# A change to a kernel

A Trainium2 kernel in raw Bass. Each change is traced through the code before it is run; then its result is given, and at the end why.

## The inputs

From the reference program:

~~~python
kernel_name = 'mk_flamingo_gated_d1_seqx_r8_426a03'
~~~

The reference program's inputs, by name, type and shape:

~~~text
x: float32 [8, 128, 128]
ctx_1024: float32 [8, 128, 128]
fside_Bx1xSxS2_0: float32 [8, 1, 128, 128]
g_xattn: float32 [1]
g_ffn: float32 [1]
L0_xattn_Wq: float32 [1024, 128]
L0_xattn_Wk: float32 [1024, 128]
L0_xattn_Wv: float32 [1024, 128]
L0_xattn_Wo: float32 [128, 1024]
L0_ffn_shared_gate: float32 [256, 128]
L0_ffn_shared_up: float32 [256, 128]
L0_ffn_shared_down: float32 [128, 256]
L0_ffn_gate_w: float32 [8, 128, 256]
L0_ffn_up_w: float32 [8, 128, 256]
L0_ffn_down_w: float32 [8, 256, 128]
L0_ffn_router_w: float32 [8, 128]
L0_ffn_routing_bias: float32 [8]
~~~

## The kernel

This version passes the check below. Parts that the changes do not touch are left out, as marked.

~~~python
from contextlib import ExitStack
from itertools import islice
import concourse.bass as bass
from concourse import mybir
ALU = mybir.AluOpType
ACT = mybir.ActivationFunctionType
F32 = mybir.dt.float32
F32R = mybir.dt.float32r
I32 = mybir.dt.int32
AX = mybir.AxisListType.X
P = 128
B = 8
HEADS = 16
DK = 64
INNER = HEADS * DK
CHUNKS = INNER // P
PAIRS = B // 2
GROUPS = 2 * B
E_ROUTED = 8
EXPERTS = E_ROUTED + 1
I_FFN = 256
EPS = 1e-5
HUGE = 3.0e38
PROJ_USES = 6
XT_USES = 2
LN2_STEPS = 10
SEED = float(0x5EF759DF - (1 << 30))
NEWTON = 3
WARM_UP = 3
def build(nc, x, ctxT, mask, wqT, wkT, wvT, woT, gu, down, routerT, rows, ident, out):
    with ExitStack() as stack:
        def sb(name, shape, dt=F32):
            return stack.enter_context(nc.sbuf_tensor(name, shape, dt))
        def bank(name):
            return stack.enter_context(nc.psum_tensor(name, [P, 512], F32))
        def sem(name):
            return stack.enter_context(nc.semaphore(name))
# ... lines 38 to 40 left out
        tanh_g = sb("tanh_g", [P, 2])
# ... lines 42 to 45 left out
        router_sb = sb("router_sb", [P, E_ROUTED])
# ... lines 47 to 49 left out
        x_sb = sb("x_sb", [P, B, P])
# ... lines 51 to 71 left out
        xn2T = sb("xn2T", [P, B * P])
        xn2T_hi, xn2T_lo = sb("xn2T_hi", [P, B * P], F32R), sb("xn2T_lo", [P, B * P], F32R)
# ... lines 74 to 76 left out
        down_sb = [sb(f"down{i}", [P, 2, P]) for i in range(2)]
        silu_sb = sb("silu_sb", [P, 2, 512])
        h_sb = sb("h_sb", [P, 2, 2, 512])
# ... lines 80 to 82 left out
        w_all = sb("w_all", [P, EXPERTS, B])
        w_col = [sb(f"w_col{i}", [P, B]) for i in range(2)]
        s_bank = [bank("s_even"), bank("s_odd")]
        pt_bank = [bank("pt0"), bank("pt1")]
        proj_bank = {"q": bank("proj_q"), "k": bank("proj_k")}
        o_bank = bank("o_bank")
        misc = bank("misc")
        g_bank, u_bank = [s_bank[0], pt_bank[0]], [s_bank[1], pt_bank[1]]
        d_bank = [proj_bank["q"], proj_bank["k"]]
        in_x0, in_x, in_ctx0, in_ctx = sem("in_x0"), sem("in_x"), sem("in_ctx0"), sem("in_ctx")
        in_w = {n: [sem(f"in_w{n}0"), sem(f"in_w{n}1")] for n in "qkv"}
        in_wo, in_ident, in_rows, in_router = sem("in_wo"), sem("in_ident"), sem("in_rows"), sem("in_router")
        in_mask = [sem("in_mask0"), sem("in_mask1")]
        in_gu = [sem("in_gu0"), sem("in_gu1")]
        in_down = [sem("in_down0"), sem("in_down1")]
        out_sem = sem("out_sem")
        tanh_ready = sem("tanh_ready")
        whi_ready = {n: sem(f"w{n}hi_ready") for n in "qkv"}
        wlo_ready = {n: [sem(f"w{n}lo_ready{i}") for i in range(2)] for n in "qkv"}
# ... lines 102 to 105 left out
        xn2_ready = sem("xn2_ready")
        xthi_ready = sem("xthi_ready")
        cvhi_ready, cvlo_ready = sem("cvhi_ready"), sem("cvlo_ready")
        misc_done, misc_free = sem("misc_done"), sem("misc_free")
        warm_ready = sem("warm_ready")
        q_done, q_free = sem("q_done"), sem("q_free")
        k_done, k_free = sem("k_done"), sem("k_free")
        s_done, ttr_done = sem("s_done"), sem("ttr_done")
        exp_done, rinv_ready, norm_done = sem("exp_done"), sem("rinv_ready"), sem("norm_done")
        t_done = sem("t_done")
        pt0_free, pt1_free = sem("pt0_free"), sem("pt1_free")
        o_done, ot_ready = sem("o_done"), sem("ot_ready")
        xn2t_ready, xn2hi_ready = sem("xn2t_ready"), sem("xn2hi_ready")
        carrier_ready = sem("carrier_ready")
        guhi_ready, gulo_ready = sem("guhi_ready"), sem("gulo_ready")
        gu_done, silu_done, h_done = sem("gu_done"), sem("silu_done"), sem("h_done")
        d_done, acc_done = sem("d_done"), sem("acc_done")
        wcol_ready = sem("wcol_ready")
        r_done, z_ready, ez_ready = sem("r_done"), sem("z_ready"), sem("ez_ready")
        route_step, shared_ready = sem("route_step"), sem("shared_ready")
        block = stack.enter_context(nc.Block())
        @block.sync
        def _(sp):
            def load_w(name, src, half):
                cols = slice(half * 512, (half + 1) * 512)
                sp.dma_start(w_raw[name][:, cols], src[:, cols]).then_inc(in_w[name][half], 16)
            load_w("k", wkT, 0)
            sp.dma_start(ctx_sb[:, 0:2 * P], ctxT[:, 0:2 * P]).then_inc(in_ctx0, 16)
            sp.dma_start(x_sb[:, 0:2, :], x[:, 0:2, :]).then_inc(in_x0, 16)
            load_w("k", wkT, 1)
            load_w("q", wqT, 0)
            load_w("q", wqT, 1)
            sp.dma_start(x_sb[:, 2:B, :], x[:, 2:B, :]).then_inc(in_x, 16)
            sp.dma_start(mask_sb[0][:], mask[0]).then_inc(in_mask[0], 16)
            load_w("v", wvT, 0)
            load_w("v", wvT, 1)
            sp.dma_start(ctx_sb[:, 2 * P:], ctxT[:, 2 * P:]).then_inc(in_ctx, 16)
            sp.dma_start(mask_sb[1][:], mask[1]).then_inc(in_mask[1], 16)
            sp.dma_start(wo_sb[:], woT).then_inc(in_wo, 16)
            sp.dma_start(router_sb[:], routerT).then_inc(in_router, 16)
            for e in range(2):
                sp.dma_start(gu_raw[e][:], gu[e]).then_inc(in_gu[e], 16)
                sp.dma_start(down_sb[e][:], down[e]).then_inc(in_down[e], 16)
            with sp.Fori(1, PAIRS) as p:
                for i in range(2):
                    sp.wait_ge(ttr_done, HEADS * (2 * p + i - 1))
                    sp.dma_start(mask_sb[i][:], mask[bass.ds(2 * p + i, 1)].rearrange("o q k -> (o q) k")).then_inc(in_mask[i], 16)
            def load_expert(e, i):
                sp.wait_ge(gulo_ready, e - 1)
                sp.dma_start(gu_raw[i][:], gu[bass.ds(e, 1)].rearrange("o h i -> (o h) i")).then_inc(in_gu[i], 16)
                sp.wait_ge(d_done, 2 * (e - 1))
                sp.dma_start(down_sb[i][:], down[bass.ds(e, 1)].rearrange("o i c h -> (o i) c h")).then_inc(in_down[i], 16)
            with sp.Fori(1, EXPERTS // 2) as q:
                load_expert(2 * q, 0)
                load_expert(2 * q + 1, 1)
            load_expert(EXPERTS - 1, 0)
            for half in range(2):
                sp.wait_ge(acc_done, 2 * (EXPERTS - 1) + half + 1)
                tiles = slice(half * B // 2, (half + 1) * B // 2)
                sp.dma_start(out[:, tiles, :], x_sb[:, tiles, :]).then_inc(out_sem, 16)
            sp.wait_ge(out_sem, 32)
        @block.tensor
        def _(pe):
            def three_pass(dst, a_hi, a_lo, b_hi, b_lo):
                pe.matmul(dst, a_hi, b_hi, start=True, stop=False)
                pe.matmul(dst, a_lo, b_hi, start=False, stop=False)
                return pe.matmul(dst, a_hi, b_lo, start=False, stop=True)
            def xn_transposes(batches, bank):
                for i, b in enumerate(batches):
                    mm = pe.transpose(bank[:, i * P:(i + 1) * P], xn[:, b, :], ident_sb[:])
                mm.then_inc(misc_done, 1)
            def project_unit(name, cols, u, at, done):
                hi, lo = (xT_hi, xT_lo) if name == "q" else (ck_hi, ck_lo)
                for c in (2 * u, 2 * u + 1):
                    w = slice(c * P, (c + 1) * P)
                    mm = three_pass(at[:, (c % 2) * 2 * P:(c % 2 + 1) * 2 * P], w_hi[name][:, w], w_lo[name][:, w],
                                    hi[:, cols], lo[:, cols])
                mm.then_inc(done, 1)
            def project(pair, u, name):
                free, done = (q_free, q_done) if name == "q" else (k_free, k_done)
                pe.wait_ge(free, PROJ_USES * pair + u)
                project_unit(name, bass.ds(pair * 2 * P, 2 * P), u, proj_bank[name], done)
            def project_v(pair, i):
                tok = slice(i * P, (i + 1) * P)
                pe.wait_ge(cvlo_ready, pair + 1)
                for half, (name, free, done) in enumerate((("q", q_free, q_done), ("k", k_free, k_done))):
                    pe.wait_ge(free, PROJ_USES * pair + 4 + i)
                    cols = slice(half * 512, (half + 1) * 512)
                    three_pass(proj_bank[name][:], cv_hi[:, tok], cv_lo[:, tok], w_hi["v"][:, cols],
                               w_lo["v"][:, cols]).then_inc(done, 1)
            def scores(g, pair, r, units=None):
                i, half = r // 2, r % 2
                q_units, k_units = units or (2 * half + 2, 2 * half + 2)
                pe.wait_ge(q_free, PROJ_USES * pair + q_units)
                pe.wait_ge(k_free, PROJ_USES * pair + k_units)
                if not (isinstance(g, int) and g == 0):
                    pe.wait_ge(ttr_done, 8 * g)
                for j in range(4):
                    for odd in range(2):
                        rows = slice(DK * odd, DK * (odd + 1))
                        mm = pe.matmul(s_bank[odd][:, j * P:(j + 1) * P], qT[rows, 4 * half + j, i * P:(i + 1) * P],
                                       kT[rows, 4 * half + j, i * P:(i + 1) * P], start=True, stop=True)
                mm.then_inc(s_done, 1)
            def transposes(g, r):
                for u, free in enumerate((pt0_free, pt1_free)):
                    pe.wait_ge(norm_done, 2 * g + u + 1)
                    if not (isinstance(g, int) and g == 0):
                        pe.wait_ge(free, g)
                    for j in range(4):
                        mm = pe.transpose(pt_bank[u][:, j * P:(j + 1) * P], probs[:, r, 4 * u + j, :], ident_sb[:])
                    mm.then_inc(t_done, 1)
            def values(g, pair, r):
                i, half = r // 2, r % 2
                pe.wait_ge(q_free, PROJ_USES * pair + 5 + i)
                pe.wait_ge(k_free, PROJ_USES * pair + 5 + i)
                pe.wait_ge(pt0_free, g + 1)
                pe.wait_ge(pt1_free, g + 1)
                if not (isinstance(g, int) and g == 0):
                    pe.wait_ge(ot_ready, g)
                for j in range(4):
                    for odd in range(2):
                        h = 8 * half + 2 * j + odd
                        mm = pe.matmul(o_bank[DK * odd:DK * (odd + 1), j * P:(j + 1) * P],
                                       v_sb[i][:, h * DK:(h + 1) * DK], probsT[:, half, 2 * j + odd, :],
                                       start=True, stop=True)
                mm.then_inc(o_done, 1)
            def out_project(b, use):
                pe.wait_ge(ot_ready, 2 * b + 2)
                pe.wait_ge(misc_free, use)
                for c in range(CHUNKS):
                    mm = pe.matmul(misc[:, 0:P], oT[:, c // 4, c % 4, :], wo_sb[:, c, :],
                                   start=(c == 0), stop=(c == CHUNKS - 1))
                mm.then_inc(misc_done, 1)
            def xn2_transposes(batches, use):
                pe.wait_ge(xn2_ready, batches[-1] + 1)
                pe.wait_ge(misc_free, use)
                xn_transposes(batches, misc)
            pe.wait_ge(warm_ready, 1)
            for _ in range(WARM_UP):
                pe.matmul(misc[:], warm[:, 0:P], warm[:], start=True, stop=True)
            first = slice(0, 2 * P)
            pe.wait_ge(cklo_ready, 1)
            pe.wait_ge(wlo_ready["k"][0], 1)
            project_unit("k", first, 0, proj_bank["k"], k_done)
            project_unit("k", first, 1, proj_bank["q"], q_done)
            pe.wait_ge(in_ident, 16)
            pe.wait_ge(xn_ready, 2)
            xn_transposes(range(2), misc)
            pe.wait_ge(wlo_ready["k"][1], 1)
            pe.wait_ge(k_free, 1)
            project_unit("k", first, 2, proj_bank["k"], k_done)
            pe.wait_ge(wlo_ready["q"][0], 1)
            pe.wait_ge(misc_free, 1)
            pe.wait_ge(q_free, 1)
            project_unit("q", first, 0, proj_bank["q"], q_done)
            pe.wait_ge(k_free, 2)
            project_unit("q", first, 1, proj_bank["k"], k_done)
            pe.wait_ge(q_free, 2)
            project_unit("k", first, 3, proj_bank["q"], q_done)
            pe.wait_ge(wlo_ready["q"][1], 1)
            pe.wait_ge(k_free, 3)
            project_unit("q", first, 2, proj_bank["k"], k_done)
            scores(0, 0, 0, units=(2, 3))
# ... lines 269 to 307 left out
                out_project(2 * p + 1, use + 1)
                scores(g + 6, p + 1, 2)
                project_v(p + 1, 1)
                values(g + 4, p + 1, 0)
            def gate_up(n, i, half, c):
                tok = slice(half * 512, (half + 1) * 512)
                for dst, at in ((g_bank[c], c * P), (u_bank[c], I_FFN + c * P)):
                    mm = three_pass(dst[:], gu_hi[i][:, at:at + P], gu_lo[i][:, at:at + P], xn2T_hi[:, tok], xn2T_lo[:, tok])
                mm.then_inc(gu_done, 1)
            def down_step(j, i, half):
                pe.wait_ge(h_done, 2 * j + 2)
                for t in range(4):
                    for c in range(2):
                        mm = pe.matmul(d_bank[half][:, t * P:(t + 1) * P], h_sb[:, half, c, t * P:(t + 1) * P],
                                       down_sb[i][:, c, :], start=(c == 0), stop=(c == 1))
                mm.then_inc(d_done, 1)
            last = PAIRS - 1
            use = XT_USES + B - 1
            transposes(13, 1)
            scores(15, last, 3)
            values(13, last, 1)
            xn2_transposes(range(4), use)
            transposes(14, 2)
            out_project(B - 2, use + 1)
            values(14, last, 2)
            transposes(15, 3)
            xn2_transposes(range(4, B - 1), use + 2)
            values(15, last, 3)
            pe.wait_ge(gulo_ready, 1)
            pe.wait_ge(ttr_done, 8 * GROUPS)
            gate_up(0, 0, 0, 0)
            out_project(B - 1, use + 3)
            gate_up(1, 0, 0, 1)
            pe.wait_ge(in_down[0], 16)
            down_step(0, 0, 0)
            xn2_transposes(range(B - 1, B), use + 4)
            pe.wait_ge(h_done, 1)
            pe.wait_ge(misc_free, use + 5)
            pe.wait_ge(in_router, 16)
            for t in range(B):
                mm = pe.matmul(misc[:, t * E_ROUTED:(t + 1) * E_ROUTED], xn2T[:, t * P:(t + 1) * P], router_sb[:],
                               start=True, stop=True)
            mm.then_inc(r_done, 1)
            gate_up(2, 0, 1, 0)
            pe.wait_ge(h_done, 2)
            gate_up(3, 0, 1, 1)
            with pe.Fori(0, E_ROUTED // 2) as q:
                for s in range(4):
                    j = 4 * q + 2 + s
                    i = (s // 2 + 1) % 2
                    if s % 2 == 0:
                        pe.wait_ge(gulo_ready, 2 * q + 2 + s // 2)
                    for c in range(2):
                        pe.wait_ge(h_done, 2 * j + c - 1)
                        gate_up(2 * j + c, i, s % 2, c)
                    if s % 2 == 1:
                        pe.wait_ge(in_down[i], 16 * (q + 1 if i else q + 2))
                    pe.wait_ge(acc_done, j - 1)
                    down_step(j - 1, i if s % 2 else 1 - i, 1 - s % 2)
            pe.wait_ge(acc_done, 2 * EXPERTS - 2)
            down_step(2 * EXPERTS - 1, 0, 1)
        @block.scalar
        def _(act):
            act.wait_ge(warm_ready, 1)
            act.activation(act_scratch[:], warm[:, 0:1], ACT.Exp)
            def split_hi(name, half):
                act.wait_ge(in_w[name][half], 16)
                cols = slice(half * 512, (half + 1) * 512)
                act.copy(w_hi[name][:, cols], w_raw[name][:, cols]).then_inc(whi_ready[name], 1)
            def xT_hi_part(n, batches, bank):
                act.wait_ge(misc_done, n)
                act.copy(xT_hi[:, batches[0] * P:(batches[-1] + 1) * P], bank[:, 0:len(batches) * P]).then_inc(xthi_ready, 1)
            def copy_q(pair, u):
                act.wait_ge(q_done, PROJ_USES * pair + u + 1)
                act.copy(qT[:, 2 * u:2 * u + 2, :].rearrange("p c t -> p (c t)"), proj_bank["q"][:]).then_inc(q_free, 1)
            def copy_v(pair, i):
                act.wait_ge(q_done, PROJ_USES * pair + 5 + i)
                act.copy(v_sb[i][:, 0:512], proj_bank["q"][:]).then_inc(q_free, 1)
            def exps(g, r, u):
                for l in range(4 * u, 4 * u + 4):
                    act.wait_ge(ttr_done, 8 * g + l + 1)
                    e = act.activation(probs[:, r, l, :], probs[:, r, l, :], ACT.Exp, bias=negmax[:, r, l:l + 1],
                                       scale=-1.0, accum_out=rowsum[:, r, l:l + 1])
                e.then_inc(exp_done, 1)
            def copy_pt(g, r):
                act.wait_ge(t_done, 2 * g + 1)
                act.copy(probsT[:, r % 2, 0:4, :].rearrange("p h q -> p (h q)"), pt_bank[0][:]).then_inc(pt0_free, 1)
            def copy_xn2T(batches, use):
                act.wait_ge(misc_done, use + 1)
                cols, n = slice(batches[0] * P, (batches[-1] + 1) * P), len(batches) * P
                act.copy(xn2T_hi[:, cols], misc[:, 0:n]).then_inc(xn2hi_ready, 1)
                act.copy(xn2T[:, cols], misc[:, 0:n]).then_inc(xn2t_ready, 1)
            split_hi("k", 0)
            act.wait_ge(in_ctx0, 16)
            act.copy(ck_hi[:, 0:2 * P], ctx_sb[:, 0:2 * P]).then_inc(ckhi_ready, 1)
            split_hi("k", 1)
            split_hi("q", 0)
            split_hi("q", 1)
            def copy_first(dst, u, n):
                act.wait_ge(q_done, n)
                act.copy(dst[:, 2 * u:2 * u + 2, :].rearrange("p c t -> p (c t)"), proj_bank["q"][:]).then_inc(q_free, 1)
            copy_first(kT, 1, 1)
            xT_hi_part(1, range(2), misc)
# ... lines 411 to 413 left out
            copy_first(kT, 3, 3)
            act.wait_ge(in_rows, 16)
            act.activation(tanh_g[:], gates, ACT.Tanh).then_inc(tanh_ready, 1)
            copy_first(qT, 3, 4)
            exps(0, 0, 0)
# ... lines 419 to 445 left out
                copy_pt(g + 4, 0)
                exps(g + 6, 2, 0)
                copy_v(p + 1, 1)
                exps(g + 6, 2, 1)
            def silu(n, c):
                act.wait_ge(gu_done, n + 1)
                act.activation(silu_sb[:, c, :], g_bank[c][:], ACT.Silu).then_inc(silu_done, 1)
            use = XT_USES + B - 1
            copy_pt(13, 1)
            exps(15, 3, 0)
            exps(15, 3, 1)
            copy_xn2T(range(4), use)
            copy_pt(14, 2)
            copy_pt(15, 3)
            copy_xn2T(range(4, B - 1), use + 2)
            silu(0, 0)
            silu(1, 1)
            copy_xn2T(range(B - 1, B), use + 4)
            silu(2, 0)
            silu(3, 1)
            act.wait_ge(z_ready, 1)
            act.activation(ez[:], z[:], ACT.Exp, scale=-1.0).then_inc(ez_ready, 1)
            with act.Fori(0, E_ROUTED // 2) as q:
                for s in range(4):
                    for c in range(2):
                        silu(8 * q + 4 + 2 * s + c, c)
        @block.vector
        def _(dve):
            def carry_wait(column):
                dve.memset(carrier[:, column:column + 1], 0.0)
            def norm1_steps(tiles, n):
                a, b = tiles[0], tiles[-1] + 1
                var, sq, y = half_var[:, a:b], square[:, a:b], rstd[:, a:b]
                for t in tiles:
                    dve.bn_stats(stats[:, t, :], x_sb[:, t, :]).then_inc(ln1_step, 1)
                    yield
                n += b - a
# ... lines 483 to 487 left out
                dve.wait_ge(ln1_step, n)
                dve.tensor_scalar(var, moments[:, a:b, 1], EPS, -0.5, ALU.add, ALU.mult).then_inc(ln1_step, 1)
                yield
                dve.wait_ge(ln1_step, n + 1)
                dve.tensor_scalar(y.bitcast(I32), var.bitcast(I32), -0.5, SEED, ALU.mult, ALU.add).then_inc(ln1_step, 1)
                yield
                n += 2
# ... lines 495 to 510 left out
            def split_lo(name, half):
                dve.wait_ge(whi_ready[name], half + 1)
                cols = slice(half * 512, (half + 1) * 512)
                dve.tensor_tensor(w_lo[name][:, cols], w_raw[name][:, cols], w_hi[name][:, cols].bitcast(F32),
                                  ALU.subtract).then_inc(wlo_ready[name][half], 1)
            def xT_lo_part(n, batches, bank):
                dve.wait_ge(xthi_ready, n)
                cols = slice(batches[0] * P, (batches[-1] + 1) * P)
                dve.tensor_tensor(xT_lo[:, cols], bank[:, 0:len(batches) * P], xT_hi[:, cols].bitcast(F32),
                                  ALU.subtract).then_inc(misc_free, 1)
            def copy_k(pair, u):
                dve.wait_ge(k_done, PROJ_USES * pair + u + 1)
                dve.tensor_copy(kT[:, 2 * u:2 * u + 2, :].rearrange("p c t -> p (c t)"), proj_bank["k"][:]).then_inc(k_free, 1)
            def copy_v(pair, i):
                dve.wait_ge(k_done, PROJ_USES * pair + 5 + i)
                dve.tensor_copy(v_sb[i][:, 512:], proj_bank["k"][:]).then_inc(k_free, 1)
            def mask_max(g, b2, r, between=iter(())):
                dve.wait_ge(s_done, g + 1)
                dve.wait_ge(in_mask[r // 2], 16 * (b2 + 1))
                carry_wait(0)
                for l in range(8):
                    dve.tensor_tensor_reduce(probs[:, r, l, :], s_bank[l % 2][:, (l // 2) * P:(l // 2 + 1) * P],
                                             mask_sb[r // 2][:], -1.0, HUGE, ALU.add, ALU.min,
                                             negmax[:, r, l:l + 1]).then_inc(ttr_done, 1)
                    next(between, None)
            def recips(g, r, quads=(0, 1)):
                for u in quads:
                    dve.wait_ge(exp_done, 2 * g + u + 1)
                    dve.reciprocal(rinv[:, r, 4 * u:4 * u + 4], rowsum[:, r, 4 * u:4 * u + 4]).then_inc(rinv_ready, 1)
            def copy_pt(g, r):
                dve.wait_ge(t_done, 2 * g + 2)
                dve.tensor_copy(probsT[:, r % 2, 4:8, :].rearrange("p h q -> p (h q)"), pt_bank[1][:]).then_inc(pt1_free, 1)
            def copy_o(g, r):
                dve.wait_ge(o_done, g + 1)
                dve.tensor_copy(oT[:, r % 2, :, :].rearrange("p c q -> p (c q)"), o_bank[:]).then_inc(ot_ready, 1)
            def x_of(b):
                return x_sb[:, bass.ds(b, 1), :].rearrange("p o d -> p (o d)")
            def add_attention(b, use):
                dve.wait_ge(misc_done, use + 1)
                dve.scalar_tensor_tensor(x_of(b), misc[:, 0:P], tanh_g[:, 0:1], x_of(b), ALU.mult, ALU.add).then_inc(misc_free, 1)
            def norm2_steps(b, use):
                n = LN2_STEPS * b
                dve.wait_ge(misc_free, use + 1)
                carry_wait(1)
                dve.bn_stats(stats2[:], x_of(b)).then_inc(ln2_step, 1)
                yield
                dve.wait_ge(ln2_step, n + 1)
                carry_wait(1)
                dve.bn_aggr(moments2[:], stats2[:]).then_inc(ln2_step, 1)
                yield
                dve.wait_ge(ln2_step, n + 2)
                dve.tensor_scalar(half_var2[:], moments2[:, 1:2], EPS, -0.5, ALU.add, ALU.mult).then_inc(ln2_step, 1)
                yield
                dve.wait_ge(ln2_step, n + 3)
                dve.tensor_scalar(rstd2[:].bitcast(I32), half_var2[:].bitcast(I32), -0.5, SEED, ALU.mult,
                                  ALU.add).then_inc(ln2_step, 1)
                yield
                for k in range(NEWTON):
                    dve.wait_ge(ln2_step, n + 4 + 2 * k)
                    dve.tensor_scalar(square2[:], rstd2[:], rstd2[:], half_var2[:], ALU.mult, ALU.mult).then_inc(ln2_step, 1)
                    yield
                    dve.wait_ge(ln2_step, n + 5 + 2 * k)
                    dve.scalar_tensor_tensor(rstd2[:], square2[:], 1.5, rstd2[:], ALU.add, ALU.mult).then_inc(ln2_step, 1)
                    yield
                dve.wait_ge(ln2_step, n + LN2_STEPS)
                xn_b = xn[:, bass.ds(b, 1), :].rearrange("p o d -> p (o d)")
                dve.tensor_scalar(xn_b, x_of(b), moments2[:, 0:1], rstd2[:], ALU.subtract, ALU.mult).then_inc(xn2_ready, 1)
                yield
            def run(steps, count):
                for _ in range(count):
                    next(steps, None)
            def finish(steps):
                for _ in steps:
                    pass
            def xn2T_lo_part(n, batches):
                dve.wait_ge(xn2hi_ready, n)
                dve.wait_ge(xn2t_ready, n)
                cols = slice(batches[0] * P, (batches[-1] + 1) * P)
                dve.tensor_tensor(xn2T_lo[:, cols], misc[:, 0:len(batches) * P], xn2T_hi[:, cols].bitcast(F32),
                                  ALU.subtract).then_inc(misc_free, 1)
            def copy_first(dst, u, n):
                dve.wait_ge(k_done, n)
                dve.tensor_copy(dst[:, 2 * u:2 * u + 2, :].rearrange("p c t -> p (c t)"), proj_bank["k"][:]).then_inc(k_free, 1)
            dve.memset(warm[:], 0.0).then_inc(warm_ready, 1)
            split_lo("k", 0)
            dve.wait_ge(ckhi_ready, 1)
            dve.tensor_tensor(ck_lo[:, 0:2 * P], ctx_sb[:, 0:2 * P], ck_hi[:, 0:2 * P].bitcast(F32),
                              ALU.subtract).then_inc(cklo_ready, 1)
# ... lines 599 to 627 left out
            with dve.Fori(0, PAIRS - 1) as p:
# ... lines 629 to 661 left out
                finish(steps)
            def hidden(n, half, c):
                dve.wait_ge(silu_done, n + 1)
                dve.tensor_tensor(h_sb[:, half, c, :], silu_sb[:, c, :], u_bank[c][:], ALU.mult).then_inc(h_done, 1)
            def column(e, i):
                dve.tensor_copy(w_col[i][:], w_all[:, bass.ds(e, 1), :].rearrange("p o t -> p (o t)")).then_inc(wcol_ready, 1)
            def add_expert(j, e, i, half):
                dve.wait_ge(d_done, j + 1)
                dve.wait_ge(wcol_ready, e + 1)
                if not (isinstance(j, int) and j < 2):
                    dve.wait_ge(acc_done, j - 1)
                for t in range(4):
                    tile = 4 * half + t
                    a = dve.scalar_tensor_tensor(x_sb[:, tile, :], d_bank[half][:, t * P:(t + 1) * P],
                                                 w_col[i][:, tile:tile + 1], x_sb[:, tile, :], ALU.mult, ALU.add)
                a.then_inc(acc_done, 1)
            use = XT_USES + B - 1
            copy_pt(13, 1)
            mask_max(15, PAIRS - 1, 3)
            copy_o(13, 1)
            recips(15, 3)
            xn2T_lo_part(1, range(4))
            copy_pt(14, 2)
            add_attention(B - 2, use + 1)
            steps = norm2_steps(B - 2, use + 1)
            run(steps, 2)
            copy_o(14, 2)
            run(steps, 4)
            finish(steps)
            copy_pt(15, 3)
            copy_o(15, 3)
            xn2T_lo_part(2, range(4, B - 1))
            dve.tensor_copy(w_all[:, 0, :], tanh_g[:, 1:2].to_broadcast([P, B])).then_inc(shared_ready, 1)
            dve.wait_ge(shared_ready, 1)
            column(0, 0)
            hidden(0, 0, 0)
            add_attention(B - 1, use + 3)
            steps = norm2_steps(B - 1, use + 3)
            run(steps, 8)
            hidden(1, 0, 1)
            finish(steps)
            xn2T_lo_part(3, range(B - 1, B))
            add_expert(0, 0, 0, 0)
            dve.wait_ge(in_rows, 16)
            dve.wait_ge(r_done, 1)
            dve.tensor_tensor(z[:], misc[:, 0:B * E_ROUTED].rearrange("p (t e) -> p t e", t=B),
                              bias_sb.unsqueeze(1).to_broadcast([P, B, E_ROUTED]), ALU.add).then_inc(z_ready, 1)
            hidden(2, 1, 0)
            hidden(3, 1, 1)
            def tiles(a):
                return a[:].unsqueeze(2).to_broadcast([P, B, E_ROUTED])
            def routing_steps():
                done = [0]
                def chained(instruction):
                    done[0] += 1
                    instruction.then_inc(route_step, 1)
                    return done[0]
                def first_of(values, top, hot):
                    yield chained(dve.tensor_reduce(top[:], values[:], AX, ALU.max))
                    yield chained(dve.tensor_tensor(cand[:], values[:], tiles(top), ALU.is_equal))
                    yield chained(dve.tensor_tensor(cand[:], cand[:], iota_sb.unsqueeze(1).to_broadcast([P, B, E_ROUTED]), ALU.mult))
                    yield chained(dve.tensor_reduce(first[:], cand[:], AX, ALU.min))
                    yield chained(dve.tensor_tensor(hot[:], cand[:], tiles(first), ALU.is_equal))
                yield chained(dve.tensor_scalar(den[:], ez[:], 1.0, None, ALU.add))
                yield chained(dve.reciprocal(prob[:], den[:]))
                yield from first_of(prob, top1, hot1)
                yield chained(dve.scalar_tensor_tensor(prob2[:], hot1[:], -2.0, prob[:], ALU.mult, ALU.add))
                yield from first_of(prob2, top2, hot2)
                yield chained(dve.tensor_tensor(total[:], top1[:], top2[:], ALU.add))
                yield chained(dve.reciprocal(total[:], total[:]))
                yield chained(dve.tensor_scalar(total[:], total[:], tanh_g[:, 1:2], None, ALU.mult))
                yield chained(dve.tensor_tensor(hot1[:], hot1[:], tiles(top1), ALU.mult))
                yield chained(dve.tensor_tensor(hot2[:], hot2[:], tiles(top2), ALU.mult))
                yield chained(dve.tensor_tensor(hot1[:], hot1[:], hot2[:], ALU.add))
                yield chained(dve.tensor_tensor(w_all[:, 1:, :].rearrange("p e t -> p t e"), hot1[:], tiles(total), ALU.mult))
            ROUTING_STEPS = 20
            def run_routing(steps, count):
                for _ in range(count):
                    n = next(steps, None)
                    if n is not None:
                        dve.wait_ge(route_step, n)
            def two_experts(q, routing=iter(())):
                for s in range(4):
                    j = 4 * q + 2 + s
                    for c in range(2):
                        hidden(2 * j + c, s % 2, c)
                        run_routing(routing, ROUTING_STEPS // 3)
                    i = (s // 2 + 1) % 2
                    e = 2 * q + 1 + s // 2
                    if s % 2:
                        run_routing(routing, ROUTING_STEPS)
                        dve.wait_ge(route_step, ROUTING_STEPS)
                        column(e, i)
                        add_expert(j - 1, e, i, 0)
                    else:
                        add_expert(j - 1, e - 1, 1 - i, 1)
            routing = routing_steps()
            dve.wait_ge(ez_ready, 1)
            run_routing(routing, ROUTING_STEPS // 3)
            two_experts(0, routing)
            with dve.Fori(1, E_ROUTED // 2) as q:
                two_experts(q)
            add_expert(2 * EXPERTS - 1, E_ROUTED, 0, 1)
        @block.gpsimd
        def _(pool):
            pool.memset(carrier[:, 2:3], 0.0).then_inc(carrier_ready, 1)
            pool.wait_ge(carrier_ready, 1)
            def carry_wait():
                pool.tensor_tensor(carrier[:, 3:4], carrier[:, 2:3], carrier[:, 2:3], ALU.add)
            def split_ctx(pair):
                cols = bass.ds(pair * 2 * P, 2 * P)
                pool.tensor_copy(cv_hi[:], ctx_sb[:, cols]).then_inc(cvhi_ready, 1)
                pool.wait_ge(cvhi_ready, pair + 1)
                carry_wait()
                pool.tensor_tensor(cv_lo[:], ctx_sb[:, cols], cv_hi[:].bitcast(F32), ALU.subtract).then_inc(cvlo_ready, 1)
            def split_lo(name, half):
                pool.wait_ge(whi_ready[name], half + 1)
                cols = slice(half * 512, (half + 1) * 512)
                pool.tensor_tensor(w_lo[name][:, cols], w_raw[name][:, cols], w_hi[name][:, cols].bitcast(F32),
                                   ALU.subtract).then_inc(wlo_ready[name][half], 1)
            def normalise(g, r):
                for u in range(2):
                    quad = probs[:, r, 4 * u:4 * u + 4, :]
                    pool.wait_ge(rinv_ready, 2 * g + u + 1)
                    pool.tensor_tensor(quad, quad, rinv[:, r, 4 * u:4 * u + 4].unsqueeze(2).to_broadcast([P, 4, P]),
                                       ALU.mult).then_inc(norm_done, 1)
            def split_expert(e, i, n):
                pool.wait_ge(in_gu[i], 16 * n)
                carry_wait()
                pool.tensor_copy(gu_hi[i][:], gu_raw[i][:]).then_inc(guhi_ready, 1)
                pool.wait_ge(guhi_ready, e + 1)
                pool.tensor_tensor(gu_lo[i][:], gu_raw[i][:], gu_hi[i][:].bitcast(F32), ALU.subtract).then_inc(gulo_ready, 1)
            pool.dma_start(ident_sb[:], ident).then_inc(in_ident, 16)
            pool.dma_start(rows_sb[:], rows.partition_broadcast(P)).then_inc(in_rows, 16)
            split_lo("k", 1)
            split_lo("q", 1)
            pool.wait_ge(in_ctx0, 16)
            split_ctx(0)
            split_lo("v", 0)
            split_lo("v", 1)
            pool.wait_ge(in_ctx, 16)
            pool.tensor_copy(ck_hi[:, 2 * P:], ctx_sb[:, 2 * P:]).then_inc(ckhi_rest, 1)
            pool.wait_ge(ckhi_rest, 1)
            pool.tensor_tensor(ck_lo[:, 2 * P:], ctx_sb[:, 2 * P:], ck_hi[:, 2 * P:].bitcast(F32),
                               ALU.subtract).then_inc(cklo_rest, 1)
            for g in range(3):
                normalise(g, g)
            with pool.Fori(0, PAIRS - 1) as p:
                normalise(4 * p + 3, 3)
                pool.wait_ge(k_done, PROJ_USES * (p + 1))
                carry_wait()
                split_ctx(p + 1)
                for r in range(3):
                    normalise(4 * p + 4 + r, r)
            split_expert(0, 0, 1)
            normalise(GROUPS - 1, 3)
            split_expert(1, 1, 1)
            def next_expert(e, i, n):
                pool.wait_ge(gu_done, 4 * (e - 1))
                split_expert(e, i, n)
            with pool.Fori(1, EXPERTS // 2) as q:
                next_expert(2 * q, 0, q + 1)
                next_expert(2 * q + 1, 1, q + 1)
            next_expert(EXPERTS - 1, 0, EXPERTS // 2 + 1)
def kernel(x, ctx_1024, fside_Bx1xSxS2_0, g_xattn, g_ffn, L0_xattn_Wq, L0_xattn_Wk, L0_xattn_Wv, L0_xattn_Wo,
           L0_ffn_shared_gate, L0_ffn_shared_up, L0_ffn_shared_down, L0_ffn_gate_w, L0_ffn_up_w, L0_ffn_down_w,
# ... lines 828 to 852 left out
    args = {n: nc.dram_tensor(n, v.shape, mybir.dt.from_np(v.dtype), kind="ExternalInput").ap() for n, v in arrays.items()}
    args["out"] = nc.dram_tensor("out", (P, B, P), F32, kind="ExternalOutput").ap()
# ... lines 855 to 858 left out
~~~

## The check

Each version is built for the chip and then run in the instruction-level simulator with its race detector on. The run must end, and the outputs must be finite and agree with the reference within bounds. A version can fail by a data race, a semaphore race, a deadlock, NaN or inf, wrong values, a read of memory that it has not written, or a refusal by the build. The simulator fills memory that was never written with NaN and refuses most reads of bytes that still belong to an earlier tile.

## Change 1, to the kernel above

~~~diff
--- before.py
+++ after.py
@@ -18,6 +18,7 @@
 GROUPS = 2 * B
 E_ROUTED = 8
 EXPERTS = E_ROUTED + 1
+STEPS = 2 * EXPERTS
 I_FFN = 256
 EPS = 1e-5
 HUGE = 3.0e38
@@ -89,6 +90,7 @@
         misc = bank("misc")
         g_bank, u_bank = [s_bank[0], pt_bank[0]], [s_bank[1], pt_bank[1]]
         d_bank = [proj_bank["q"], proj_bank["k"]]
+        last_bank = [misc, o_bank]
         in_x0, in_x, in_ctx0, in_ctx = sem("in_x0"), sem("in_x"), sem("in_ctx0"), sem("in_ctx")
         in_w = {n: [sem(f"in_w{n}0"), sem(f"in_w{n}1")] for n in "qkv"}
         in_wo, in_ident, in_rows, in_router = sem("in_wo"), sem("in_ident"), sem("in_rows"), sem("in_router")
@@ -120,6 +122,7 @@
         guhi_ready, gulo_ready = sem("guhi_ready"), sem("gulo_ready")
         gu_done, silu_done, h_done = sem("gu_done"), sem("silu_done"), sem("h_done")
         d_done, acc_done = sem("d_done"), sem("acc_done")
+        d_last, acc_last = sem("d_last"), sem("acc_last")
         wcol_ready = sem("wcol_ready")
         r_done, z_ready, ez_ready = sem("r_done"), sem("z_ready"), sem("ez_ready")
         route_step, shared_ready = sem("route_step"), sem("shared_ready")
@@ -159,11 +162,12 @@
                 load_expert(2 * q, 0)
                 load_expert(2 * q + 1, 1)
             load_expert(EXPERTS - 1, 0)
-            for half in range(2):
-                sp.wait_ge(acc_done, 2 * (EXPERTS - 1) + half + 1)
-                tiles = slice(half * B // 2, (half + 1) * B // 2)
+            sp.wait_ge(acc_done, STEPS - 1)
+            sp.dma_start(out[:, 0:B // 2, :], x_sb[:, 0:B // 2, :]).then_inc(out_sem, 16)
+            for n, tiles in ((1, slice(B // 2, B // 2 + 2)), (2, slice(B // 2 + 2, B))):
+                sp.wait_ge(acc_last, n)
                 sp.dma_start(out[:, tiles, :], x_sb[:, tiles, :]).then_inc(out_sem, 16)
-            sp.wait_ge(out_sem, 32)
+            sp.wait_ge(out_sem, 48)
         @block.tensor
         def _(pe):
             def three_pass(dst, a_hi, a_lo, b_hi, b_lo):
@@ -236,10 +240,6 @@
                     mm = pe.matmul(misc[:, 0:P], oT[:, c // 4, c % 4, :], wo_sb[:, c, :],
                                    start=(c == 0), stop=(c == CHUNKS - 1))
                 mm.then_inc(misc_done, 1)
-            def xn2_transposes(batches, use):
-                pe.wait_ge(xn2_ready, batches[-1] + 1)
-                pe.wait_ge(misc_free, use)
-                xn_transposes(batches, misc)
             pe.wait_ge(warm_ready, 1)
             for _ in range(WARM_UP):
                 pe.matmul(misc[:], warm[:, 0:P], warm[:], start=True, stop=True)
@@ -314,44 +314,57 @@
                 for dst, at in ((g_bank[c], c * P), (u_bank[c], I_FFN + c * P)):
                     mm = three_pass(dst[:], gu_hi[i][:, at:at + P], gu_lo[i][:, at:at + P], xn2T_hi[:, tok], xn2T_lo[:, tok])
                 mm.then_inc(gu_done, 1)
+            def down_tile(dst, i, half, t):
+                for c in range(2):
+                    mm = pe.matmul(dst, h_sb[:, half, c, t * P:(t + 1) * P], down_sb[i][:, c, :], start=(c == 0), stop=(c == 1))
+                return mm
             def down_step(j, i, half):
                 pe.wait_ge(h_done, 2 * j + 2)
                 for t in range(4):
-                    for c in range(2):
-                        mm = pe.matmul(d_bank[half][:, t * P:(t + 1) * P], h_sb[:, half, c, t * P:(t + 1) * P],
-                                       down_sb[i][:, c, :], start=(c == 0), stop=(c == 1))
+                    mm = down_tile(d_bank[half][:, t * P:(t + 1) * P], i, half, t)
                 mm.then_inc(d_done, 1)
             last = PAIRS - 1
             use = XT_USES + B - 1
+            def router(tiles):
+                for t in tiles:
+                    mm = pe.matmul(o_bank[:, t * E_ROUTED:(t + 1) * E_ROUTED], xn2T[:, t * P:(t + 1) * P], router_sb[:],
+                                   start=True, stop=True)
+                return mm
             transposes(13, 1)
+            pe.wait_ge(xn2_ready, 4)
+            pe.wait_ge(misc_free, use)
+            xn_transposes(range(4), misc)
             scores(15, last, 3)
             values(13, last, 1)
-            xn2_transposes(range(4), use)
             transposes(14, 2)
             out_project(B - 2, use + 1)
             values(14, last, 2)
             transposes(15, 3)
-            xn2_transposes(range(4, B - 1), use + 2)
-            values(15, last, 3)
             pe.wait_ge(gulo_ready, 1)
             pe.wait_ge(ttr_done, 8 * GROUPS)
             gate_up(0, 0, 0, 0)
-            out_project(B - 1, use + 3)
+            values(15, last, 3)
+            pe.wait_ge(xn2_ready, 6)
+            pe.wait_ge(k_free, PROJ_USES * PAIRS)
+            xn_transposes(range(4, 6), proj_bank["k"])
+            out_project(B - 1, use + 2)
+            pe.wait_ge(in_router, 16)
             gate_up(1, 0, 0, 1)
+            pe.wait_ge(xn2t_ready, 2)
+            router(range(6))
             pe.wait_ge(in_down[0], 16)
             down_step(0, 0, 0)
-            xn2_transposes(range(B - 1, B), use + 4)
+            pe.wait_ge(xn2_ready, B)
+            pe.wait_ge(misc_free, use + 4)
+            xn_transposes(range(6, B), misc)
             pe.wait_ge(h_done, 1)
             pe.wait_ge(misc_free, use + 5)
-            pe.wait_ge(in_router, 16)
-            for t in range(B):
-                mm = pe.matmul(misc[:, t * E_ROUTED:(t + 1) * E_ROUTED], xn2T[:, t * P:(t + 1) * P], router_sb[:],
-                               start=True, stop=True)
-            mm.then_inc(r_done, 1)
             gate_up(2, 0, 1, 0)
+            pe.wait_ge(xn2t_ready, 3)
+            router(range(6, B)).then_inc(r_done, 1)
             pe.wait_ge(h_done, 2)
             gate_up(3, 0, 1, 1)
-            with pe.Fori(0, E_ROUTED // 2) as q:
+            def two_experts(q):
                 for s in range(4):
                     j = 4 * q + 2 + s
                     i = (s // 2 + 1) % 2
@@ -362,10 +375,17 @@
                         gate_up(2 * j + c, i, s % 2, c)
                     if s % 2 == 1:
                         pe.wait_ge(in_down[i], 16 * (q + 1 if i else q + 2))
-                    pe.wait_ge(acc_done, j - 1)
+                    if not (isinstance(q, int) and j < 3):
+                        pe.wait_ge(acc_done, j - 2)
                     down_step(j - 1, i if s % 2 else 1 - i, 1 - s % 2)
-            pe.wait_ge(acc_done, 2 * EXPERTS - 2)
-            down_step(2 * EXPERTS - 1, 0, 1)
+            two_experts(0)
+            with pe.Fori(1, E_ROUTED // 2) as q:
+                two_experts(q)
+            pe.wait_ge(h_done, 2 * STEPS)
+            for t in range(4):
+                mm = down_tile(last_bank[t // 2][:, (t % 2) * P:(t % 2 + 1) * P], 0, 1, t)
+                if t % 2:
+                    mm.then_inc(d_last, 1)
         @block.scalar
         def _(act):
             act.wait_ge(warm_ready, 1)
@@ -392,11 +412,11 @@
             def copy_pt(g, r):
                 act.wait_ge(t_done, 2 * g + 1)
                 act.copy(probsT[:, r % 2, 0:4, :].rearrange("p h q -> p (h q)"), pt_bank[0][:]).then_inc(pt0_free, 1)
-            def copy_xn2T(batches, use):
-                act.wait_ge(misc_done, use + 1)
-                cols, n = slice(batches[0] * P, (batches[-1] + 1) * P), len(batches) * P
-                act.copy(xn2T_hi[:, cols], misc[:, 0:n]).then_inc(xn2hi_ready, 1)
-                act.copy(xn2T[:, cols], misc[:, 0:n]).then_inc(xn2t_ready, 1)
+            def copy_xn2T(batches, n, bank):
+                act.wait_ge(misc_done, n)
+                cols, width = slice(batches[0] * P, (batches[-1] + 1) * P), len(batches) * P
+                act.copy(xn2T_hi[:, cols], bank[:, 0:width]).then_inc(xn2hi_ready, 1)
+                act.copy(xn2T[:, cols], bank[:, 0:width]).then_inc(xn2t_ready, 1)
             split_hi("k", 0)
             act.wait_ge(in_ctx0, 16)
             act.copy(ck_hi[:, 0:2 * P], ctx_sb[:, 0:2 * P]).then_inc(ckhi_ready, 1)
@@ -452,15 +472,15 @@
                 act.activation(silu_sb[:, c, :], g_bank[c][:], ACT.Silu).then_inc(silu_done, 1)
             use = XT_USES + B - 1
             copy_pt(13, 1)
+            copy_xn2T(range(4), use + 1, misc)
             exps(15, 3, 0)
             exps(15, 3, 1)
-            copy_xn2T(range(4), use)
             copy_pt(14, 2)
             copy_pt(15, 3)
-            copy_xn2T(range(4, B - 1), use + 2)
             silu(0, 0)
+            copy_xn2T(range(4, 6), use + 3, proj_bank["k"])
             silu(1, 1)
-            copy_xn2T(range(B - 1, B), use + 4)
+            copy_xn2T(range(6, B), use + 5, misc)
             silu(2, 0)
             silu(3, 1)
             act.wait_ge(z_ready, 1)
@@ -582,11 +602,11 @@
             def finish(steps):
                 for _ in steps:
                     pass
-            def xn2T_lo_part(n, batches):
+            def xn2T_lo_part(n, batches, bank):
                 dve.wait_ge(xn2hi_ready, n)
                 dve.wait_ge(xn2t_ready, n)
                 cols = slice(batches[0] * P, (batches[-1] + 1) * P)
-                dve.tensor_tensor(xn2T_lo[:, cols], misc[:, 0:len(batches) * P], xn2T_hi[:, cols].bitcast(F32),
+                dve.tensor_tensor(xn2T_lo[:, cols], bank[:, 0:len(batches) * P], xn2T_hi[:, cols].bitcast(F32),
                                   ALU.subtract).then_inc(misc_free, 1)
             def copy_first(dst, u, n):
                 dve.wait_ge(k_done, n)
@@ -678,33 +698,33 @@
             use = XT_USES + B - 1
             copy_pt(13, 1)
             mask_max(15, PAIRS - 1, 3)
+            xn2T_lo_part(1, range(4), misc)
             copy_o(13, 1)
             recips(15, 3)
-            xn2T_lo_part(1, range(4))
             copy_pt(14, 2)
             add_attention(B - 2, use + 1)
             steps = norm2_steps(B - 2, use + 1)
             run(steps, 2)
             copy_o(14, 2)
-            run(steps, 4)
+            run(steps, 3)
+            copy_pt(15, 3)
             finish(steps)
-            copy_pt(15, 3)
+            dve.tensor_copy(w_all[:, 0, :], tanh_g[:, 1:2].to_broadcast([P, B])).then_inc(shared_ready, 1)
             copy_o(15, 3)
-            xn2T_lo_part(2, range(4, B - 1))
-            dve.tensor_copy(w_all[:, 0, :], tanh_g[:, 1:2].to_broadcast([P, B])).then_inc(shared_ready, 1)
+            hidden(0, 0, 0)
             dve.wait_ge(shared_ready, 1)
             column(0, 0)
-            hidden(0, 0, 0)
+            xn2T_lo_part(2, range(4, 6), proj_bank["k"])
             add_attention(B - 1, use + 3)
             steps = norm2_steps(B - 1, use + 3)
             run(steps, 8)
             hidden(1, 0, 1)
             finish(steps)
-            xn2T_lo_part(3, range(B - 1, B))
             add_expert(0, 0, 0, 0)
+            xn2T_lo_part(3, range(6, B), misc)
             dve.wait_ge(in_rows, 16)
             dve.wait_ge(r_done, 1)
-            dve.tensor_tensor(z[:], misc[:, 0:B * E_ROUTED].rearrange("p (t e) -> p t e", t=B),
+            dve.tensor_tensor(z[:], o_bank[:, 0:B * E_ROUTED].rearrange("p (t e) -> p t e", t=B),
                               bias_sb.unsqueeze(1).to_broadcast([P, B, E_ROUTED]), ALU.add).then_inc(z_ready, 1)
             hidden(2, 1, 0)
             hidden(3, 1, 1)
@@ -740,28 +760,50 @@
                     n = next(steps, None)
                     if n is not None:
                         dve.wait_ge(route_step, n)
-            def two_experts(q, routing=iter(())):
+            def two_experts(q):
                 for s in range(4):
                     j = 4 * q + 2 + s
+                    i = (s // 2 + 1) % 2
                     for c in range(2):
                         hidden(2 * j + c, s % 2, c)
-                        run_routing(routing, ROUTING_STEPS // 3)
-                    i = (s // 2 + 1) % 2
                     e = 2 * q + 1 + s // 2
                     if s % 2:
-                        run_routing(routing, ROUTING_STEPS)
-                        dve.wait_ge(route_step, ROUTING_STEPS)
                         column(e, i)
                         add_expert(j - 1, e, i, 0)
                     else:
                         add_expert(j - 1, e - 1, 1 - i, 1)
             routing = routing_steps()
             dve.wait_ge(ez_ready, 1)
-            run_routing(routing, ROUTING_STEPS // 3)
-            two_experts(0, routing)
+            run_routing(routing, 5)
+            hidden(4, 0, 0)
+            run_routing(routing, 2)
+            hidden(5, 0, 1)
+            run_routing(routing, 5)
+            hidden(6, 1, 0)
+            run_routing(routing, 2)
+            hidden(7, 1, 1)
+            run_routing(routing, ROUTING_STEPS)
+            add_expert(1, 0, 0, 1)
+            column(1, 1)
+            add_expert(2, 1, 1, 0)
+            hidden(8, 0, 0)
+            hidden(9, 0, 1)
+            add_expert(3, 1, 1, 1)
+            hidden(10, 1, 0)
+            hidden(11, 1, 1)
+            column(2, 0)
+            add_expert(4, 2, 0, 0)
             with dve.Fori(1, E_ROUTED // 2) as q:
                 two_experts(q)
-            add_expert(2 * EXPERTS - 1, E_ROUTED, 0, 1)
+            dve.wait_ge(acc_done, STEPS - 2)
+            for t in range(B // 2):
+                tile = B // 2 + t
+                if t % 2 == 0:
+                    dve.wait_ge(d_last, t // 2 + 1)
+                a = dve.scalar_tensor_tensor(x_sb[:, tile, :], last_bank[t // 2][:, (t % 2) * P:(t % 2 + 1) * P],
+                                             w_col[0][:, tile:tile + 1], x_sb[:, tile, :], ALU.mult, ALU.add)
+                if t % 2:
+                    a.then_inc(acc_last, 1)
         @block.gpsimd
         def _(pool):
             pool.memset(carrier[:, 2:3], 0.0).then_inc(carrier_ready, 1)
@@ -804,8 +846,10 @@
             pool.wait_ge(ckhi_rest, 1)
             pool.tensor_tensor(ck_lo[:, 2 * P:], ctx_sb[:, 2 * P:], ck_hi[:, 2 * P:].bitcast(F32),
                                ALU.subtract).then_inc(cklo_rest, 1)
+            split_expert(0, 0, 1)
             for g in range(3):
                 normalise(g, g)
+            split_expert(1, 1, 1)
             with pool.Fori(0, PAIRS - 1) as p:
                 normalise(4 * p + 3, 3)
                 pool.wait_ge(k_done, PROJ_USES * (p + 1))
@@ -813,9 +857,7 @@
                 split_ctx(p + 1)
                 for r in range(3):
                     normalise(4 * p + 4 + r, r)
-            split_expert(0, 0, 1)
             normalise(GROUPS - 1, 3)
-            split_expert(1, 1, 1)
             def next_expert(e, i, n):
                 pool.wait_ge(gu_done, 4 * (e - 1))
                 split_expert(e, i, n)
~~~

### Trace

1. Hunks in order.
- New `STEPS` = 18, `last_bank = [misc, o_bank]`, semaphores `d_last`, `acc_last`.
- SP: three output DMAs, waiting on `acc_done` 17 and `acc_last` 1, 2; final `out_sem` 48.
- PE: `xn2_transposes` inlined with batches 0-3 (misc), 4-5 (`proj_bank["k"]`), 6-7 (misc). The router writes `o_bank` in two parts. The tail is reordered, the loop wait becomes `acc_done >= j - 2`, and the last down step writes `last_bank`.
- ACT: `copy_xn2T` takes a count and a bank and is reordered.
- DVE: `xn2T_lo_part` takes a bank, `z` reads `o_bank`, q = 0 is unrolled, and the last add reads `last_bank`.
- Pool: `split_expert(0, 0, 1)` and `split_expert(1, 1, 1)` move ahead of or among the first normalises.

2. misc counts, with `use` = 9. PE increments of `misc_done`: transposes 0-3 give 10, `out_project(6, 10)` 11, transposes 4-5 12, `out_project(7, use + 2)` 13, transposes 6-7 14. ACT waits for 10, 12, 14; `add_attention` waits for 11 and 13. These match. DVE increments of `misc_free`: lo part 1 gives 10, add(6) 11, lo part 2 12, add(7) 13, lo part 3 14. `out_project(7, 11)` needs misc free of add(6)'s read, which is increment 11. Transposes 6-7 wait for `use + 4` = 13, add(7). `gate_up(2, ...)` waits for 14, which covers lo parts 2 and 3. `norm2_steps(7, 12)` waits for 13. The counts hold.

3. Can a `misc_free` or `misc_done` wait be met by the wrong increment? All `misc_done` increments are attached to matmuls. The Trainium skill, "TensorE: Matmul & The Clock Gate", states that matmuls start and end in program order. All `misc_free` increments in the printed tail come from DVE, each attached to its instruction. The removed helper carried `xn2_ready` and `misc_free` waits; the inlined forms carry `xn2_ready` 4, 6 and 8 for batches ending at 3, 5 and 7, the same `batches[-1] + 1` rule.

4. `proj_bank["k"]` as a transpose target. The write waits on `k_free >= 24`, the last `copy_v`. ACT reads the bank after `misc_done` 12 with two copies, then DVE reads it in `xn2T_lo_part(2, ...)` after `xn2hi_ready` and `xn2t_ready` 2, so those engines do not overlap. This bank is also `d_bank[1]`; is its next writer ordered after the DVE read? That writer is `down_step(1, 0, 1)`, after `pe.wait_ge(misc_free, use + 5)` = 14, which is past increment 12. Closed.

5. `o_bank` as router target. `values(15)` writes it and `copy_o(15, 3)` reads it, raising `ot_ready` to 16. `router(range(6))` follows `out_project(7, ...)`, which waits for `ot_ready >= 2 * 7 + 2` = 16. The router's `xn2T` columns are covered by `xn2t_ready` 2 and then 3, and `in_router` is waited on before the first call. Each router matmul has `start=True, stop=True` on its own columns, so nothing accumulates and earlier data stays. DVE reads 64 columns after `r_done`, attached to the last router matmul.

6. `gate_up(0, 0, 0, 0)` now precedes `values(15)`. It writes `g_bank[0]` = `s_bank[0]` and `u_bank[0]` = `s_bank[1]`, freed by `ttr_done` 128. It reads `xn2T_lo` columns 0-511, covered by `misc_free` 10 in `out_project(6, 10)`. `gate_up(1, ..., c=1)` writes both `pt_bank`s, after `values(15)` has waited for `pt0_free` and `pt1_free` 16. `down_step(0, 0, 0)` writes `proj_bank["q"]` after the `q_free` wait of `values`, 18 + 5 + 1 = 24.

7. The loop wait `acc_done >= j - 2` before `down_step(j - 1)`. That step writes `d_bank[(j - 1) % 2]`, last read by `add_expert(j - 3)`. In the unrolled DVE code `add_expert(n)` runs in order 0, 1, 2, ..., raising `acc_done` to n + 1, so j - 3 gives j - 2. For j = 2 there is no earlier down step in `d_bank[1]` (step 4). j = 3 waits for 1; j = 9 waits for 7 = `add_expert(6)`, bank 0; j = 17 waits for 15 = `add_expert(14)`.

8. `h_sb` reuse. DVE now runs `hidden(4)` to `hidden(7)` before `add_expert(1)`. `hidden(4, 0, 0)` overwrites half 0, read by `down_step(0)`, already waited on in `add_expert(0)`. `hidden(6, 1, 0)` overwrites `h_sb[:, 1, 0]`, read by `down_step(1)`. It waits for `silu_done` 7, which follows `gu_done` 7 from `gate_up(6)`. PE issues `down_step(1)` at the end of s = 0, before `gate_up(6)`, and matmuls complete in order, so the read has ended. `hidden(8)` follows `add_expert(2)`, `hidden(10)` follows `add_expert(3)`.

9. Deadlock in the tail? PE s = 0 needs `h_done` 3, 4, raised before routing. `down_step(1)` needs 4. s = 1 needs 5, 6, and `down_step(2)` needs 6 and `acc_done` 1. `gate_up(8)` needs `h_done` 7. DVE `add_expert(1)` and `(2)` need `d_done` 2, 3, none of which waits on them. On ACT, `copy_xn2T(range(4))` needs only the early transposes, and `exps(15)` follows. `hidden(0)` needs `silu(0)`, after `copy_pt(15)`; `copy_o(15)` needs `values(15)`, whose waits DVE meets earlier. `xn2_ready` 4 and 6 come from the DVE loop, whose lines are left out; the verdict does not rest on their position.

10. Routing and `w_col`. The 20 steps run as 5, 2, 5, 2, 6, each followed by its `route_step` wait, so `column(1, 1)` reads a finished `w_all`. `column(2, 0)` overwrites `w_col[0]`, last read by `add_expert(1)`; `add_expert(3)` has waited for `acc_done` 2. In the loop, `column(3, 1)` follows `add_expert(5)`, which waits for 4, covering `add_expert(3)`. Expert and slot pairs: 1→(0, slot 0), 2, 3→(1, slot 1), 4, 5→(2, slot 0), consistent.

11. Last step. PE waits for `h_done` 36 and writes misc columns 0-255 and `o_bank` columns 0-255, each tile one start/stop pair. The last readers are lo part 3 (`misc_free` 14) and the `z` add, which precedes `z_ready`, ACT's exp and later silus, and so `h_done` 36. DVE reads misc after `d_last` 1 while PE writes `o_bank`, a different bank. `acc_done` 16 covers `add_expert(15)` on tiles 4-7; `add_expert(16)` waited for `wcol_ready` 9. SP stores tiles 0-3 at 17, then 4-5 and 6-7: three DMAs, 48. `down_sb[0]` for expert 8 was waited on at j = 17, 16 · 5. SP's largest `d_done` wait is 14 of 17.

12. Pool. `split_expert(0, 0, 1)` waits for `in_gu[0]`; SP issues both `gu` loads before its first wait, so the early stall resolves. PE first reads `gu_hi` and `gu_lo` after `gulo_ready`. Their declarations are left out. SP's `load_expert(2)` sits behind the mask loop and waits for `gulo_ready` 1 and `d_done` 2 as before.

13. Weighing. No printed access is unordered and no wait cycle appears. The riskiest new access is `hidden(6, 1, 0)` overwriting `h_sb` ahead of `add_expert(1)`, closed by `act.wait_ge(gu_done, n + 1)` through in-order matmul completion. Next is the router write to `o_bank`, closed by `pe.wait_ge(ot_ready, 2 * b + 2)`. The forecast is a pass.

Verdict before the run: it passes the check (chance of passing: 77 in 100).

### Result

The version passed the check.

## Why change 1 passed

A near version failed with a data race:

~~~text
PsumBankConflict: PSUM bank conflict (core 0): Activation READ(proj_k) and the earlier PE WRITE(proj_k) both use PSUM bank 5, partitions 0-31, and nothing orders them: the earlier instruction is PE instruction #707 and engine Activation is only synchronized with PE instructions through #703.
Prior Instruction I-768 :  PE Matmult out=[dt.float32@proj_k_set+280:[[512, 128], [1, 8]]] in=[dt.float32@router_sb_set:[[8, 128], [1, 8]], dt.float32@xn2T_set+384:[[1024, 128], [1, 128]]] start_tensor_calc=True stop_tensor_calc=True tile_size=(128, 128) tile_position=(0, 0) 
[cut]
~~~

From that version to this one (the hunks that bear on the fault; 4 others are left out):

~~~diff
--- before.py
+++ after.py
@@ -314,20 +315,18 @@
                     mm = three_pass(dst[:], gu_hi[i][:, at:at + P], gu_lo[i][:, at:at + P], xn2T_hi[:, tok], xn2T_lo[:, tok])
                 mm.then_inc(gu_done, 1)
-            def down_step(j, i, half, last=False):
+            def down_tile(dst, i, half, t):
+                for c in range(2):
+                    mm = pe.matmul(dst, h_sb[:, half, c, t * P:(t + 1) * P], down_sb[i][:, c, :], start=(c == 0), stop=(c == 1))
+                return mm
+            def down_step(j, i, half):
                 pe.wait_ge(h_done, 2 * j + 2)
                 for t in range(4):
-                    for c in range(2):
-                        mm = pe.matmul(d_bank[half][:, t * P:(t + 1) * P], h_sb[:, half, c, t * P:(t + 1) * P],
-                                       down_sb[i][:, c, :], start=(c == 0), stop=(c == 1))
-                    if last:
-                        mm.then_inc(d_last, 1)
-                if not last:
-                    mm.then_inc(d_done, 1)
+                    mm = down_tile(d_bank[half][:, t * P:(t + 1) * P], i, half, t)
+                mm.then_inc(d_done, 1)
             last = PAIRS - 1
             use = XT_USES + B - 1
             def router(tiles):
                 for t in tiles:
-                    at = 2 * P + t * E_ROUTED
-                    mm = pe.matmul(proj_bank["k"][:, at:at + E_ROUTED], xn2T[:, t * P:(t + 1) * P], router_sb[:],
+                    mm = pe.matmul(o_bank[:, t * E_ROUTED:(t + 1) * E_ROUTED], xn2T[:, t * P:(t + 1) * P], router_sb[:],
                                    start=True, stop=True)
                 return mm
@@ -349,10 +348,9 @@
             pe.wait_ge(k_free, PROJ_USES * PAIRS)
             xn_transposes(range(4, 6), proj_bank["k"])
+            out_project(B - 1, use + 2)
             pe.wait_ge(in_router, 16)
-            router(range(4))
-            out_project(B - 1, use + 2)
             gate_up(1, 0, 0, 1)
             pe.wait_ge(xn2t_ready, 2)
-            router(range(4, 6))
+            router(range(6))
             pe.wait_ge(in_down[0], 16)
             down_step(0, 0, 0)
@@ -724,5 +725,5 @@
             dve.wait_ge(in_rows, 16)
             dve.wait_ge(r_done, 1)
-            dve.tensor_tensor(z[:], proj_bank["k"][:, 2 * P:2 * P + B * E_ROUTED].rearrange("p (t e) -> p t e", t=B),
+            dve.tensor_tensor(z[:], o_bank[:, 0:B * E_ROUTED].rearrange("p (t e) -> p t e", t=B),
                               bias_sb.unsqueeze(1).to_broadcast([P, B, E_ROUTED]), ALU.add).then_inc(z_ready, 1)
             hidden(2, 1, 0)
~~~

The easiest break was the bank chosen for the router output. The rule comes from the Trainium skill, "PSUM — Partial Sum Buffer": two engines in one bank and quadrant collide even on disjoint columns. The message agrees.

The near version ran `router(range(4))` into `proj_bank["k"]` straight after `xn_transposes(range(4, 6), proj_bank["k"])`. I-768 writes `proj_k_set+280` = 256 + 3·8 and reads `xn2T_set+384` = 3·128, so it is tile 3. The ACT read is likely `copy_xn2T(range(4, 6), use + 3, proj_bank["k"])`, columns 0-255. Its wait, `misc_done` 12, is raised by the last transpose, likely #703, and says nothing of the four router matmuls that end at #707.

This version sends the router to `o_bank[:, t * E_ROUTED:(t + 1) * E_ROUTED]`. After the transposes, PE next writes `proj_bank["k"]` in `down_step(1, 0, 1)`, behind `pe.wait_ge(misc_free, use + 5)` = 14; the DVE read raises 12 and itself waits for both ACT copies.

In `o_bank`, `router(range(6))` follows `out_project(B - 1, use + 2)`, whose `pe.wait_ge(ot_ready, 2 * b + 2)` = 16 covers `copy_o(15, 3)`. The `z` add waits for `r_done`, attached to the last router matmul. Behaviour on a chip: not run.

The trace in hindsight. The forecast was right. Steps 4 and 5 decided it: they closed the readers and next writer of `proj_bank["k"]` and the router write to `o_bank`. Step 13 ranked that write second, behind `h_sb`; the near run failed on the router's bank.

Step 9 is false in "whose waits DVE meets earlier": of the waits in `values(15, last, 3)`, `q_free` 24 and `pt0_free` 16 are raised by ACT.

Left-out lines underlie step 2 (counts standing at 9), step 4 (`k_free` 24 as the last `copy_v`), step 9 (`xn2_ready` 4 and 6) and step 12 (the `gu_hi`, `gu_lo` declarations). The pass settles these for the simulator.

To carry over. When a matmul output is moved into a PSUM bank that another engine reads, check that a semaphore orders each reader against every PE write to that bank and quadrant, not only against the write that produced its own columns.
